# A change to a kernel

A Trainium2 kernel in raw Bass. Each change is traced through the code before it is run; then its result is given, and at the end why.

## The inputs

From the reference program:

~~~python
kernel_name = 'mk_vit_tower_cls_d2_tok_img256_r4_4430fb'
~~~

The reference program's inputs, by name, type and shape:

~~~text
x: float32 [32, 1, 224, 224]
cls_tok: float32 [1, 1, 64]
L0_tok_W: float32 [64, 49]
L0_tok_b: float32 [64]
L0_tok_pos: float32 [1, 1024, 64]
L0_attn_wq: float32 [64, 64]
L0_attn_wk: float32 [64, 64]
L0_attn_wv: float32 [64, 64]
L0_attn_wa: float32 [64, 128]
L0_attn_wg: float32 [64, 64]
L0_attn_wo: float32 [64, 64]
L0_attn_gn_weight: float32 [64]
L0_attn_gn_bias: float32 [64]
L0_attn_bias: float32 [64]
L0_ffn_attention_mask: float32 [8, 1, 1, 1024]
L0_ffn_wr: float32 [64, 1]
L0_ffn_br: float32 [1]
L0_ffn_w1: float32 [64, 256]
L0_ffn_b1: float32 [256]
L0_ffn_w2: float32 [256, 64]
L0_ffn_b2: float32 [64]
L1_attn_W_ih: float32 [64, 64]
L1_attn_W_hh: float32 [64, 64]
L1_attn_b_ih: float32 [64]
L1_attn_b_hh: float32 [64]
L1_ffn_ln1_w: float32 [64]
L1_ffn_ln2_w: float32 [64]
L1_ffn_wq: float32 [64, 64]
L1_ffn_wk: float32 [32, 64]
L1_ffn_wv: float32 [32, 64]
L1_ffn_wo: float32 [64, 64]
L1_ffn_router_w: float32 [8, 64]
L1_ffn_w1: float32 [8, 170, 64]
L1_ffn_w2: float32 [8, 64, 170]
L1_ffn_w3: float32 [8, 170, 64]
~~~

## The kernel

This version passes the check below. Parts that the changes do not touch are left out, as marked.

~~~python
import numpy as np
import concourse.bass as bass
from concourse import mybir
from contextlib import ExitStack
F32 = mybir.dt.float32
BF16 = mybir.dt.bfloat16
ALU = mybir.AluOpType
ACT = mybir.ActivationFunctionType
AX = mybir.AxisListType
B = 32
D = 64
T = 1025
CH = 257
HP = 2 * CH
TP = 2 * HP
PD = 49
KSEL = 511
NH, NKV, HD = 4, 2, 16
TB, NTB = 114, 9
SB, NSB = 128, 8
TC, NTC = 342, 3
TQ = TC * NTC
NE, HID = 8, 170
NTL = -(-NE * HID // 128)
RB = 103
# ... lines 26 to 29 left out
NT = len(TERMS)
class Place:
# ... lines 32 to 35 left out
    def sb(self, ctx, name, shape, dt=F32):
        return ctx.enter_context(self.nc.sbuf_tensor(name, shape, dt))
    def ps(self, ctx, name, shape, dt=F32):
        return ctx.enter_context(self.nc.psum_tensor(name, shape, dt))
    def sem(self, name):
        self.used.append(self.sems.enter_context(self.nc.semaphore(name)))
        return self.used[-1]
# ... lines 43 to 46 left out
            def _(sp):
                for s in used:
                    sp.sem_clear(s)
# ... lines 50 to 53 left out
def mm2(nc, out, lhsT, rhs, start=True, stop=True):
    for c in range(2):
        last = nc.tensor.matmul(out[:, c, 0:CH], lhsT, rhs[:, c, :], start=start, stop=stop)
    return last
# ... lines 58 to 70 left out
        def _(sp):
            for dst, src in dmas:
                sp.dma_start(dst, src).then_inc(ready, 16)
            sp.wait_ge(ready, 16 * len(dmas))
def embed_phase(nc, P, A, H):
    with ExitStack() as c:
# ... lines 77 to 86 left out
        with nc.Block() as block:
            @block.sync
            def _(sp):
                with sp.Fori(0, B // 2) as j:
                    for k in range(2):
                        i = 2 * j + k
                        sp.wait_ge(patch_free, i + 1)
                        sp.dma_start(patch[k][:], patches[:, i, :, :]).then_inc(patch_ready[k], 16)
            @block.tensor
            def _(pe):
                pe.sem_inc(patch_free, 2)
                with pe.Fori(0, B // 2) as j:
                    for k in range(2):
                        i = 2 * j + k
                        pe.wait_ge(patch_ready[k], 16 * j + 16)
                        pe.wait_ge(emb_free, i + 1)
                        last = mm2(nc, emb[k], wtok[:], patch[k])
                        last.then_inc(emb_ready, 1)
                        pe.wait_ge(emb_ready, i + 1)
                        pe.sem_inc(patch_free, 1)
            @block.vector
            def _(dve):
                nc.vector.tensor_scalar(pos[0:64, 1:HP], pos[0:64, 1:HP], tokb[0:64, 0:1], None, ALU.add)
                nc.vector.tensor_scalar(pos[64:128, :], pos[64:128, :], tokb[64:128, 0:1], None,
                                        ALU.add).then_inc(posb_ready, 1)
                dve.wait_ge(posb_ready, 1)
                dve.sem_inc(emb_free, 2)
                pos2 = pos[:].rearrange("p (c n) -> p c n", c=2)
                with dve.Fori(0, B // 2) as j:
                    for k in range(2):
                        i = 2 * j + k
                        dve.wait_ge(emb_ready, i + 1)
                        nc.vector.tensor_tensor(H[:, i, :, :], emb[k][:, :, 0:CH], pos2,
                                                ALU.add).then_inc(emb_free, 1)
def norm_phase(nc, P, name, cst, src, dst, eps, centre, spill=None):
    with ExitStack() as c:
        sq = [P.sb(c, f"{name}_sq{k}", [128, 2, CH]) for k in range(2)]
        lg = [P.sb(c, f"{name}_lg{k}", [128, 2, CH]) for k in range(2)]
        rs = [P.sb(c, f"{name}_rs{k}", [128, 2, CH]) for k in range(2)]
        cen = [P.ps(c, f"{name}_cen{k}", [128, 2, 512]) for k in range(2)]
# ... lines 127 to 182 stand in the diff
        gnb, ab = P.sb(c, "gate_gnb", [128, 1]), P.sb(c, "gate_ab", [128, 1])
        sl = [P.sb(c, f"gate_sl{k}", [128, 2, CH]) for k in range(2)]
        g = [P.ps(c, f"gate_g{k}", [128, 2, 512]) for k in range(2)]
        y = [P.ps(c, f"gate_y{k}", [128, 2, 512]) for k in range(2)]
        load_phase(nc, P, [(wg[:], A["wg"]), (wo[:], A["wo"]), (gnb[:], A["gnb"]), (ab[:], A["attn_b"])], "gate")
        wo_scaled, g_ready, silu_ready = (P.sem(f"gate_{x}") for x in ("wo_scaled", "g_ready", "silu_ready"))
        y_ready, y_added = P.sem("gate_y_ready"), P.sem("gate_y_added")
        with nc.Block() as block:
            @block.tensor
            def _(pe):
                pe.wait_ge(wo_scaled, 1)
                with pe.Fori(0, B // 2) as j:
                    for k in range(2):
                        i = 2 * j + k
                        pe.wait_ge(y_added, i + 1)
                        mm2(nc, g[k], wg[:], XN[:, i, :, :]).then_inc(g_ready, 1)
                    for k in range(2):
                        i = 2 * j + k
                        pe.wait_ge(silu_ready, i + 1)
                        mm2(nc, y[k], wo[:], sl[k]).then_inc(y_ready, 1)
            @block.scalar
            def _(act):
                act.preload_act_table_set("silu_and_others")
                with act.Fori(0, B // 2) as j:
                    for k in range(2):
                        i = 2 * j + k
                        act.wait_ge(g_ready, i + 1)
                        nc.scalar.activation(sl[k][:], g[k][:, :, 0:CH], ACT.Silu).then_inc(silu_ready, 1)
            @block.vector
            def _(dve):
                nc.vector.tensor_scalar(wo[:], wo[:], gnb[:, 0:1], None, ALU.mult).then_inc(wo_scaled, 1)
                dve.sem_inc(y_added, 2)
                with dve.Fori(0, B // 2) as j:
                    for k in range(2):
                        i = 2 * j + k
                        dve.wait_ge(y_ready, i + 1)
                        nc.vector.scalar_tensor_tensor(H[:, i, :, :], y[k][:, :, 0:CH], ab[:, 0:1], H[:, i, :, :],
                                                       ALU.add, ALU.add).then_inc(y_added, 1)
def token_weight_phase(nc, P, A, XN, wr_rows):
    with ExitStack() as c:
# ... lines 223 to 227 left out
        stored = [P.sem(f"wr_stored{k}") for k in range(2)]
        with nc.Block() as block:
            @block.tensor
            def _(pe):
                with pe.Fori(0, B // 2) as j:
                    for k in range(2):
                        i = 2 * j + k
                        pe.wait_ge(w_copied, i + 1)
                        mm2(nc, w[k], wr[:], XN[:, i, :, :]).then_inc(w_ready, 1)
            @block.scalar
            def _(act):
                act.sem_inc(w_copied, 2)
                for k in range(2):
                    act.sem_inc(stored[k], 32)
                with act.Fori(0, B // 2) as j:
                    for k in range(2):
                        i = 2 * j + k
                        act.wait_ge(w_ready, i + 1)
                        act.wait_ge(stored[k], 32 * j + 32)
                        nc.scalar.activation(row[k][:], w[k][:, :, 0:CH], ACT.Identity,
                                             bias=br[:, 0:1]).then_inc(w_copied, 1)
# ... lines 249 to 260 left out
def top_phase(nc, P, wr_rows, sel_rows):
    with ExitStack() as c:
        w = P.sb(c, "top_w", [B, TP])
        left = P.sb(c, "top_left", [B, T + 1])
        most = P.sb(c, "top_most", [B, 8])
        loaded, step, stored = P.sem("top_loaded"), P.sem("top_step"), P.sem("top_stored")
# ... lines 267 to 269 left out
            def _(sp):
                sp.dma_start(w[:], wr_rows.rearrange("b h n -> b (h n)")).then_inc(loaded, 16)
                sp.wait_ge(step, 2 + 128 + 3)
                sp.dma_start(sel_rows.rearrange("b h n -> b (h n)"), w[:]).then_inc(stored, 16)
                sp.wait_ge(stored, 16)
# ... lines 275 to 289 left out
def mlp_phase(nc, P, A, H, XN, sel_rows):
    with ExitStack() as c:
# ... lines 292 to 302 left out
        with nc.Block() as block:
            @block.sync
            def _(sp):
                with sp.Fori(0, B // 2) as j:
                    for k in range(2):
                        i = 2 * j + k
                        sp.wait_ge(y_read, i + 1)
                        for h in range(2):
                            sp.dma_start(sel[k][64 * h:64 * h + 64, :, :].rearrange("p c n -> p (c n)"),
                                         sel_rows[bass.ds(i, 1), h, :].broadcast_to([64, HP]))\
                                .then_inc(sel_ready[k], 16)
# ... lines 314 to 329 left out
            def _(act):
                act.preload_act_table_set("gelu_apprx_tanh_and_others")
                act.sem_inc(gelu_ready, 2)
                with act.Fori(0, B // 2) as j:
                    for k in range(2):
                        i = 2 * j + k
                        for m in range(4):
                            act.wait_ge(u_ready, 4 * i + m + 1)
                            nc.scalar.activation(act_out[k][:, m, :, :], u[m % 2][:, :, 0:CH], ACT.Gelu_apprx_tanh,
                                                 bias=b1[:, m:m + 1]).then_inc(gelu_ready, 1)
            @block.gpsimd
            def _(pool):
                with pool.Fori(0, B // 2) as j:
                    for k in range(2):
                        i = 2 * j + k
                        nc.gpsimd.tensor_tensor(H[:, i, :, :], H[:, i, :, :], XN[:, i, :, :], op=ALU.add)\
                            .then_inc(r_ready, 1)
# ... lines 347 to 364 left out
def rnn_phase(nc, P, A, H, XN):
    with ExitStack() as c:
# ... lines 367 to 373 left out
        with nc.Block() as block:
            @block.tensor
            def _(pe):
                with pe.Fori(0, B // 2) as j:
                    for k in range(2):
                        i = 2 * j + k
                        for q in range(2):
                            nc.tensor.matmul(z[k][:, q, 0:CH], wih[:], XN[:, i, q, :], start=True, stop=False)
                        for q in range(2):
                            pe.wait_ge(tanh_done[q], i + 1)
                            nc.tensor.matmul(z[k][:, q, 0:CH], whh[:], hid[1 - k][:, q, :], start=False, stop=True)\
                                .then_inc(z_ready[q], 1)
# ... lines 386 to 398 left out
            def _(dve):
# ... lines 400 to 403 left out
                with dve.Fori(0, B // 2) as j:
                    for k in range(2):
# ... lines 406 to 408 left out
                        nc.vector.tensor_tensor(H[:, i, :, :], H[:, i, :, :], hid[k][:], ALU.add).then_inc(added, 1)
def qkv_phase(nc, P, A, HN, cst, parts_d, va_d):
    NQK = (NH + NKV) * HD
    with ExitStack() as c:
        wq = P.sb(c, "wqkv", [128, 2, 2, 128])
        ln1 = P.sb(c, "ln1", [128, 1])
        cos, sin = P.sb(c, "cos", [NQK, TP]), P.sb(c, "sin", [NQK, TP])
        qc = [P.sb(c, f"qc{k}", [NQK, TP]) for k in range(2)]
        qs = [P.sb(c, f"qs{k}", [NQK, TP]) for k in range(2)]
        r1 = [P.sb(c, f"r1_{k}", [NQK, TP]) for k in range(2)]
        part = [P.sb(c, f"part{k}", [NQK, 3, TP], BF16) for k in range(2)]
        vt = [P.sb(c, f"vt{k}", [128, TP]) for k in range(2)]
        va = [P.sb(c, f"va{k}", [128, NTB, NH, 32]) for k in range(2)]
        plain = [P.ps(c, f"plain{h}", [128, 2, 512]) for h in range(2)]
        turned = [P.ps(c, f"turned{h}", [128, 512]) for h in range(2)]
        vtp = [P.ps(c, f"vtp{h}", [128, 512]) for h in range(2)]
        load_phase(nc, P, [(wq[:].rearrange("p a b m -> p (a b m)"), A["wqkv"]), (ln1[:], A["ln1"]),
                           (cos[:], A["cos"]), (sin[:], A["sin"])], "qkv")
        w_scaled, ones_set = P.sem("qkv_w_scaled"), P.sem("va_ones")
        plain_ready, turned_ready = P.sem("plain_ready"), P.sem("turned_ready")
        cos_done, sin_done, v_copied = P.sem("cos_done"), P.sem("sin_done"), P.sem("v_copied")
        sum_done, p1_done, d1_done, p2_done, p3_done = (P.sem(x) for x in ("qk_sum", "part1", "rest1", "part2", "part3"))
        v_turned, va_done = P.sem("v_turned"), P.sem("va_done")
        stored = [P.sem(f"qkv_stored{k}") for k in range(2)]
        passed = P.sem("qkv_passed")
        with nc.Block() as block:
            @block.vector
            def _(dve):
                nc.vector.tensor_scalar(wq[:], wq[:], ln1[:, 0:1], None, ALU.mult).then_inc(w_scaled, 1)
                for k in range(2):
                    nc.vector.memset(va[k][:, :, :, HD:32], 1.0).then_inc(ones_set, 1)
                    nc.vector.memset(va[k][:, NTB - 1, :, 0:HD], 0.0).then_inc(ones_set, 1)
                dve.wait_ge(ones_set, 4)
# ... lines 442 to 481 stand in the diff
                with pe.Fori(0, B // 2) as j:
                    for k in range(2):
                        i = 2 * j + k
                        for h in range(2):
                            pe.wait_ge(cos_done, 2 * i + h + 1)
                            pe.wait_ge(v_copied, 2 * i + h + 1)
                            mm2(nc, plain[h], wq[:, h, 0, :], HN[:, i, :, :]).then_inc(plain_ready, 1)
                            for q in range(2):
                                pe.wait_ge(sin_done, 4 * i + 2 * h + q + 1)
                                nc.tensor.matmul(turned[q][0:NQK, 0:CH], wq[:, h, 1, 0:NQK], HN[:, i, q, :],
                                                 start=True, stop=True).then_inc(turned_ready, 1)
                        pe.wait_ge(v_copied, 2 * i + 4)
                        wait_alone(pe, va_done, i + 1, passed)
                        for b in range(NTB):
                            n = min(128, TP - 128 * b)
                            last = nc.tensor.transpose(vtp[k][0:n, 32 * b:32 * b + 32],
                                                       vt[k][96:128, 128 * b:128 * b + n],
                                                       cst["ident"][96:128, 96:128])
                        last.then_inc(v_turned, 1)
# ... lines 501 to 520 stand in the diff
                pool.sem_inc(p3_done, 2)
                with pool.Fori(0, B // 2) as j:
                    for k in range(2):
                        i = 2 * j + k
                        pool.wait_ge(p1_done, i + 1)
                        pool.wait_ge(p3_done, i + 1)
                        nc.gpsimd.tensor_tensor(r1[k][:], qc[k][:], part[k][:, 0, :], op=ALU.subtract)\
                            .then_inc(d1_done, 1)
            @block.sync
            def _(sp):
                for k in range(2):
                    sp.sem_inc(stored[k], 64)
                with sp.Fori(0, B // 2) as j:
                    for k in range(2):
                        i = 2 * j + k
                        sp.wait_ge(va_done, i + 3)
                        sp.dma_start(va_d[bass.ds(i, 1), :, :].rearrange("a p n -> (a p) n"),
                                     va[k][:].rearrange("p b h d -> p (b h d)")).then_inc(stored[k], 16)
                        for m, done in enumerate((p1_done, p2_done, p3_done)):
                            sp.wait_ge(done, i + (3 if m == 2 else 1))
                            sp.dma_start(parts_d[bass.ds(i, 1), m, :, :].rearrange("a p n -> (a p) n"),
                                         part[k][:, m, :]).then_inc(stored[k], 16)
                for k in range(2):
                    sp.wait_ge(stored[k], 64 * (B // 2) + 64)
def load_stacks(sp, parts_d, i, Q, K, arrived):
    for n, (a, b) in enumerate(TERMS):
        sp.dma_start(Q[HD * n:HD * n + HD, :, :],
                     parts_d[bass.ds(i, 1), a, 0:NH * HD, :].rearrange("z (h d) t -> d (z h) t", d=HD))\
            .then_inc(arrived, 16)
        sp.dma_start(K[HD * n:HD * n + HD, :, :],
                     parts_d[bass.ds(i, 1), b, NH * HD:(NH + NKV) * HD, :].rearrange("z (h d) t -> d (z h) t", d=HD))\
            .then_inc(arrived, 16)
def attention_phase(nc, P, A, XN, H, parts_d, va_d, cst):
    NR = HD * NT + 2
    NMX = 2 * NH * NTB
    with ExitStack() as c:
        Q = [P.sb(c, f"aq{k}", [NR, NH, TP], BF16) for k in range(3)]
        K = [P.sb(c, f"ak{k}", [NR, NKV, TP], BF16) for k in range(3)]
# ... lines 559 to 564 stand in the diff
        nm = P.sb(c, "nm", [TB, 2, NH, NTB])
        nmh = P.sb(c, "nmh", [TB, NH, NTB], BF16)
        nmT = [P.sb(c, f"nmT{k}", [NMX, TB], BF16) for k in range(2)]
        free = H[:].rearrange("p b c n -> p (b c n)")
        at = [0]
# ... lines 570 to 572 left out
        V = [carve(NTB * NH * 32).rearrange("p (b n) -> p b n", b=NTB) for _ in range(2)]
        prob = [carve(NH * TC).rearrange("p (h n) -> p h n", h=NH) for _ in range(3)]
        yv, rec, yn, lden = ([carve(TC) for _ in range(2)] for _ in range(4))
        ps = [P.ps(c, f"att_ps{n}", [128, 2, 512]) for n in range(2)]
        mp = [P.ps(c, f"att_mp{n}", [128, 512]) for n in range(2)]
        av = [P.ps(c, f"att_av{n}", [128, 512]) for n in range(2)]
        load_phase(nc, P, [(mask1f[:], A["mask1"]), (mask2f[:], A["mask2"]), (wo[:], A["attn_wo"]),
                           (sel[:], A["attn_sel"])], "att")
        set_up = P.sem("att_set_up")
# ... lines 582 to 587 stand in the diff
                nc.vector.tensor_copy(mask2[:], mask2f[:]).then_inc(set_up, 1)
        stacks_in = [P.sem(f"att_stacks_in{k}") for k in range(3)]
        rest_in = [P.sem(f"att_rest_in{k}") for k in range(2)]
        scored, expd, summed = P.sem("att_scored"), P.sem("att_exp"), P.sem("att_summed")
        mscored, reduced, joined = P.sem("att_mscored"), P.sem("att_reduced"), P.sem("att_joined")
        hi, lo, turned, nm_copied = (P.sem(f"att_{x}") for x in ("hi", "lo", "turned", "nm_copied"))
        y_copied, den_ready, rec_done, y_normed = (P.sem(f"att_{x}") for x in ("y_copied", "den_ready", "rec_done", "y_normed"))
        ln_done, rec_ready, newton = (P.sem(f"att_{x}") for x in ("ln_done", "rec_ready", "newton"))
        o_ready, o_added, passed = P.sem("att_o_ready"), P.sem("att_o_added"), P.sem("att_passed")
        units = []
        for t in range(NTB):
            n = 1 if t < 4 else 2 if t < 8 else 3
            w = TB * (t + 1) // n
            units += [(t, h, z, w * z, w) for h in range(NH) for z in range(n)]
        NU = len(units)
        pieces = [(q, s, max(SB * s, TC * q)) for q in range(NTC) for s in range(NSB + 1) if SB * s < TC * (q + 1)]
        NPC = len(pieces)
# ... lines 605 to 611 stand in the diff
                for u in (2 * p, 2 * p + 1):
                    out.append(("s", u))
                    while not last and m < NU and u >= FIRST_M + m * (LAST_M - FIRST_M) // NU:
                        out.append(("m", m))
                        m += 1
                    if not last and u == LAST_M:
                        out.append(("j", 0))
                    if not last and u == LAST_M + 2:
                        out.append(("t", 0))
                out.append(("w", p - 1))
                for q in range(NTC):
                    if p == ends[q - 1] + 2 if q else p == 1:
# ... lines 624 to 630 stand in the diff
            return out
        MAIN, TAIL = steps(False), steps(True)
        slots = {id(x): [e for e in x if e[0] in "sto"] for x in (MAIN, TAIL)}
        assert len(slots[id(MAIN)]) % 2 == 0 and NU % 2 == 0
        def keys(s):
            return SB if s < NSB else 1
        def every_image(run, before):
            before()
            run(0, 0, 0, 0, 0, MAIN, True)
            with run.eng.Fori(0, (B - 2) // 6) as j:
                for z in range(1, 7):
                    run(6 * j + z, z % 2, 3 * j + z // 2, z % 3, 2 * j + z // 3, MAIN, False)
            run(B - 1, (B - 1) % 2, (B - 1) // 2, (B - 1) % 3, (B - 1) // 3, TAIL, False)
        with nc.Block() as block:
            @block.sync
            def _(sp):
                def load(x, g):
                    load_stacks(sp, parts_d, x, Q[g], K[g], stacks_in[g])
                def rows(x, b, g):
# ... lines 650 to 652 left out
                    for a in range(2):
                        for h in range(NH):
                            r = NTB * (NH * a + h)
                            sp.dma_start(Q[g][HD * NT + a:HD * NT + a + 1, h, 0:TB * NTB].rearrange("p (t n) -> p t n", n=TB),
                                         nmT[b][r:r + NTB, :]).then_inc(rest_in[b], 16)
# ... lines 658 to 673 left out
            def _(pe):
                def top_unit(n, x, g, wait):
# ... lines 676 to 680 left out
                    last = nc.tensor.matmul(slot[0:TB, 0:w], Q[g][0:HD * NT, h, TB * t:TB * t + TB],
                                            K[g][0:HD * NT, h // 2, s:s + w], start=True, stop=not edge)
                    if edge:
                        last = nc.tensor.matmul(slot[0:TB, w - TB:w], cst["ident16"][0:TB, 0:TB],
# ... lines 685 to 695 left out
                def image(i, b, half, g, third, order, first):
                    mine = slots[id(order)]
                    def slot_free(n):
                        kind, what = mine[n - 2] if n >= 2 else slots[id(MAIN)][n - 2]
# ... lines 700 to 706 left out
                    def score(slot, u):
                        q, s, t0 = pieces[u // 2]
                        kv, w, m = u % 2, TC * (q + 1) - t0, keys(s)
                        for z in range(2):
                            a, e = t0 - SB * s, min(SB, TC * (q + 1) - SB * s)
                            edge = a < SB and s < NSB
                            last = nc.tensor.matmul(slot[0:m, z, 0:w], K[g][:, kv, SB * s:SB * s + m],
                                                    Q[g][:, 2 * kv + z, t0:t0 + w], start=True, stop=not edge)
                            if edge:
                                last = nc.tensor.matmul(slot[0:m, z, 0:e - a], cst["ident16"], mask2[:, a:e],
                                                        start=False, stop=True)
                        last.then_inc(scored, 1)
                    def weigh(p):
# ... lines 720 to 726 left out
                        for h in range(NH):
                            last = nc.tensor.matmul(av[x][32 * h:32 * h + 32, t0 - TC * q:TC],
# ... lines 729 to 735 left out
                    def project(slot, q):
                        x, t0 = (NTC * b + q) % 2, TC * (q % NTC)
                        pe.wait_ge(y_normed, NTC * i + q + 3)
                        for hf in range(2):
                            a, e = max(t0, HP * hf), min(t0 + TC, HP * hf + HP)
                            if a < e:
                                last = nc.tensor.matmul(slot[64 * hf:64 * hf + 64, 0, a - t0:e - t0],
# ... lines 743 to 772 left out
            def _(act):
                act.preload_act_table_set("natural_log_exp_and_others")
                def image(i, b, half, g, third, order, first):
                    n = 0
                    for kind, u in order:
# ... lines 778 to 784 left out
                        if kind == "s":
                            q, s, t0 = pieces[u // 2]
                            kv, w, m = u % 2, TC * (q + 1) - t0, keys(s)
                            act.wait_ge(scored, NEX * i + u + 1)
                            if kv == 0:
                                act.wait_ge(summed, NPC * i + u // 2 + 1)
                            nc.scalar.activation(prob[(u // 2) % 3][0:m, 2 * kv:2 * kv + 2, 0:w],
                                                 ps[n % 2][0:m, :, 0:w], ACT.Exp, scale=0.25).then_inc(expd, 1)
                        n += kind in "sto"
                image.eng = act
                every_image(image, lambda: act.sem_inc(expd, NEX))
            @block.vector
            def _(dve):
# ... lines 798 to 807 left out
                def join(x):
# ... lines 809 to 814 left out
                    nc.vector.tensor_scalar(nmh[:], mT, -1.0, None, ALU.mult).then_inc(hi, 1)
                    dve.wait_ge(hi, 2 * x + 1)
                    nc.vector.tensor_copy(nm[:, 0, :, :], nmh[:]).then_inc(hi, 1)
                    nc.vector.scalar_tensor_tensor(nm[:, 1, :, :], mT, -1.0, nmh[:], ALU.mult, ALU.subtract)\
                        .then_inc(lo, 1)
                def copy_turned(slot, x, b):
                    dve.wait_ge(turned, x + 1)
                    nc.vector.tensor_copy(nmT[b][:], slot[0:NMX, 0, 0:TB]).then_inc(nm_copied, 1)
# ... lines 823 to 829 stand in the diff
                    join(0)
                    copy_turned(ps[1], 0, 0)
                def image(i, b, half, g, third, order, first):
                    n = 0
                    for kind, what in order:
                        slot = ps[n % 2]
                        n += kind in "sto"
                        if first and kind in "wdro" and what < 0:
                            continue
                        if kind == "m":
                            reduce(what, i + 1)
                        elif kind == "j":
                            join(i + 1)
                        elif kind == "t":
                            copy_turned(slot, i + 1, 1 - b)
                        elif kind == "w" and what % NPC in ends:
                            q = pieces[what][0] if what >= 0 else -1
                            x = (NTC * b + q) % 2
                            dve.wait_ge(summed, NPC * i + what + 1 + 3)
                            dve.wait_ge(y_normed, NTC * i + q + 1)
                            nc.vector.tensor_copy(yv[x], av[x][:, 0:TC]).then_inc(y_copied, 1)
                        elif kind == "r":
# ... lines 852 to 863 stand in the diff
                            flatx = XN[:, img, :, :].rearrange("p c n -> p (c n)")
                            for hf in range(2):
                                a, e = max(t0, HP * hf), min(t0 + TC, HP * hf + HP)
                                if a < e:
                                    r, cs = slice(64 * hf, 64 * hf + 64), slice(a - HP * hf, e - HP * hf)
                                    last = nc.vector.tensor_tensor(flatx[r, cs], flatx[r, cs],
                                                                   slot[r, 0, a - t0:e - t0], ALU.add)
                            last.then_inc(o_added, 1)
# ... lines 872 to 877 stand in the diff
    with ExitStack() as c:
        rw, ln2 = P.sb(c, "rw", [128, E2]), P.sb(c, "ln2r", [128, 1])
        lg = [P.sb(c, f"lg{k}", [E2, NB_ * RB]) for k in range(2)]
        LT = P.sb(c, "LT", [RB, B, NB_ * E2])
        load_phase(nc, P, [(rw[:], A["rw"]), (ln2[:], A["ln2"])], "router")
        w_scaled, lg_ready, lg_copied, turned, lt_copied = (P.sem(f"rt_{x}") for x in
                                                            ("w_scaled", "lg_ready", "lg_copied", "turned", "lt_copied"))
        passed = P.sem("rt_passed")
        with ExitStack() as cc:
            lp = [P.ps(cc, f"rt_lp{k}", [E2, 2, 512]) for k in range(2)]
            tp = [P.ps(cc, f"rt_tp{k}", [RB, 512]) for k in range(2)]
            with nc.Block() as block:
                @block.vector
                def _(dve):
                    nc.vector.tensor_scalar(rw[:], rw[:], ln2[:, 0:1], None, ALU.mult).then_inc(w_scaled, 1)
                    for k in range(2):
                        nc.vector.memset(lg[k][:, HP:NB_ * RB], 0.0).then_inc(lg_copied, 1)
                    dve.sem_inc(lt_copied, 2)
                    with dve.Fori(0, B // 2) as j:
                        for k in range(2):
# ... lines 898 to 900 left out
                            nc.vector.tensor_copy(lg[k][:, 0:HP].rearrange("p (c n) -> p c n", c=2),
                                                  lp[k][:, :, 0:CH]).then_inc(lg_copied, 1)
                @block.tensor
                def _(pe):
                    pe.wait_ge(w_scaled, 1)
                    with pe.Fori(0, B // 2) as j:
                        for k in range(2):
                            i = 2 * j + k
                            pe.wait_ge(lg_copied, i + 1)
                            mm2(nc, lp[k], rw[:], FL[:, i, :, :]).then_inc(lg_ready, 1)
                        for k in range(2):
# ... lines 912 to 914 left out
                            for b in range(NB_):
                                last = nc.tensor.transpose(tp[k][:, E2 * b:E2 * b + E2], lg[k][:, RB * b:RB * b + RB],
# ... lines 917 to 919 left out
                def _(act):
                    with act.Fori(0, B // 2) as j:
                        for k in range(2):
                            i = 2 * j + k
                            act.wait_ge(turned, i + 1)
                            nc.scalar.activation(LT[:, i, :], tp[k][:, 0:NB_ * E2], ACT.Copy).then_inc(lt_copied, 1)
# ... lines 926 to 940 left out
                def _(act):
                    act.preload_act_table_set("exp_and_others")
                    act.wait_ge(e_ready, 1)
                    nc.scalar.activation(pr, pr, ACT.Exp).then_inc(e_done, 1)
# ... lines 945 to 981 left out
            staged, turned2, copied, stored = (P.sem(f"we_{x}") for x in ("staged", "turned", "copied", "stored"))
# ... lines 983 to 985 left out
                def _(act):
                    with act.Fori(0, B // 2) as j:
                        for k in range(2):
                            i = 2 * j + k
                            act.wait_ge(copied, i + 1)
                            nc.scalar.activation(st[:, k, :], LT[:, i, :], ACT.Copy).then_inc(staged, 1)
                @block.tensor
                def _(pe):
                    with pe.Fori(0, B // 2) as j:
                        for k in range(2):
                            i = 2 * j + k
                            pe.wait_ge(staged, i + 1)
                            nc.tensor.transpose(wp[k][:], st[:, k, :], cst["ident"][0:RB, 0:RB]).then_inc(turned2, 1)
                @block.vector
                def _(dve):
                    dve.sem_inc(copied, 2)
                    with dve.Fori(0, B // 2) as j:
                        for k in range(2):
                            i = 2 * j + k
                            dve.wait_ge(turned2, i + 1)
                            nc.vector.tensor_copy(WT[:, i, :], wp[k][:]).then_inc(copied, 1)
                    dve.wait_ge(copied, B + 2)
                    cut(nc, cut_done, dve, WT[:], parts[:, 0], rest[:], parts[:, 1], parts[:, 2], 0)
                @block.sync
                def _(sp):
                    for a, n in ((0, 1), (1, 3), (2, 4)):
                        sp.wait_ge(cut_done, n)
                        for b in range(NB_):
                            sp.dma_start(we_d[a, :, :, RB * b:RB * b + RB], parts[E2 * b:E2 * b + E2, a, :, :])\
                                .then_inc(stored, 16)
                    sp.wait_ge(stored, 16 * 3 * NB_)
# ... lines 1017 to 1057 left out
        stored = [P.sem(f"ex_stored{n}") for n in range(2)]
# ... lines 1059 to 1115 left out
                        def second(t, q):
                            if q == 0:
                                pe.wait_ge(weighted, NU * i + 2 * t + 2 + 4)
                                if t == 0:
                                    pe.wait_ge(y_read, i + 1)
                            for h in range(2):
                                last = nc.tensor.matmul(y[64 * h:64 * h + 64, q, 0:CH], w2[:, t, :],
                                                        hu[2 * (t % 2) + h][:, q, :], start=t == 0, stop=t == NTL - 1)
                            if q == 1:
                                last.then_inc(down, 1)
# ... lines 1126 to 1188 left out
        P = Place(nc)
        H = P.sb(ctx, "H", [128, B, 2, CH])
        XN = P.sb(ctx, "XN", [128, B, 2, CH])
        ident, centre, average = (P.sb(ctx, n, [128, 128]) for n in ("ident", "centre", "average"))
        ident16 = P.sb(ctx, "ident16", [128, 128], BF16)
        cst = {"ident": ident, "centre": centre[:], "average": average[:], "ident16": ident16[:]}
# ... lines 1195 to 1205 left out
            def _(dve):
                nc.vector.tensor_copy(ident16[:], ident[:]).then_inc(ident_cast, 1)
# ... lines 1208 to 1273 left out
    both = np.stack([wqkv, wqkv[:, turn]], 1)
# ... lines 1275 to 1300 left out
    r["cos"] = np.tile(np.cos(ang), (NH + NKV, 1)).astype(np.float32)
    r["sin"] = np.tile(np.sin(ang) * sign, (NH + NKV, 1)).astype(np.float32)
# ... lines 1303 to 1327 left out
~~~

## The check

Each version is built for the chip and then run in the instruction-level simulator with its race detector on. The run must end, and the outputs must be finite and agree with the reference within bounds. A version can fail by a data race, a semaphore race, a deadlock, NaN or inf, wrong values, a read of memory that it has not written, or a refusal by the build. The simulator fills memory that was never written with NaN and refuses most reads of bytes that still belong to an earlier tile. The race detector takes semaphore waits and drains, with what follows from them, as order. Queue order serves between TensorE's matmuls and transposes, except in the row-tile case below; on another engine it does not order a compute instruction's write after an earlier compute instruction's read, whatever the distance. It also counts as data races, when nothing orders them, two engines on one PSUM bank and 32-partition quadrant, reads included; two matmuls from different row tiles of one tiling mode into one bank and quadrant; and two Pool instructions in which different Q7 cores both read or both write the same 16 partitions, the cores being counted from each operand's start partition. A wait on an engine's compute instruction covers its earlier compute instructions. Most reads of SBUF or PSUM bytes last written under another tensor's name are refused, padding included.

## Change 1, to the kernel above

~~~diff
--- before.py
+++ after.py
@@ -127,56 +127,66 @@
         var = [P.ps(c, f"{name}_var{k}", [128, 2, 512]) for k in range(2)]
         centred, squared, var_ready = (P.sem(f"{name}_{x}") for x in ("centred", "squared", "var_ready"))
         var_read, rstd_ready, normed = (P.sem(f"{name}_{x}") for x in ("var_read", "rstd_ready", "normed"))
-        spilled = P.sem(f"{name}_spilled")
+        spilled, copied = P.sem(f"{name}_spilled"), P.sem(f"{name}_copied")
         with nc.Block() as block:
             if spill is not None:
                 @block.sync
                 def _(sp):
                     sp.dma_start(spill, src[:].rearrange("p b c n -> p (b c n)")).then_inc(spilled, 16)
                     sp.wait_ge(spilled, 16)
+            def staged(eng, first, second):
+                first(0, 0)
+                with eng.Fori(0, B // 2 - 1) as j:
+                    for k in range(2):
+                        first(2 * j + k + 1, 1 - k)
+                        second(2 * j + k, k)
+                first(B - 1, 1)
+                second(B - 2, 0)
+                second(B - 1, 1)
             @block.tensor
             def _(pe):
-                with pe.Fori(0, B // 2) as j:
+                def centre_it(i, k):
                     if centre:
-                        for k in range(2):
-                            i = 2 * j + k
-                            pe.wait_ge(normed, i + 1)
-                            mm2(nc, cen[k], cst["centre"], src[:, i, :, :]).then_inc(centred, 1)
-                    for k in range(2):
-                        i = 2 * j + k
-                        pe.wait_ge(squared, i + 1)
-                        pe.wait_ge(var_read, i + 1)
-                        mm2(nc, var[k], cst["average"], sq[k]).then_inc(var_ready, 1)
+                        pe.wait_ge(copied, i + 1)
+                        mm2(nc, cen[k], cst["centre"], src[:, i, :, :]).then_inc(centred, 1)
+                def variance(i, k):
+                    pe.wait_ge(squared, i + 3)
+                    pe.wait_ge(var_read, i + 1)
+                    mm2(nc, var[k], cst["average"], sq[k]).then_inc(var_ready, 1)
+                staged(pe, centre_it, variance)
             @block.scalar
             def _(act):
+                def square(i, k):
+                    if centre:
+                        act.wait_ge(copied, i + 3)
+                        nc.scalar.activation(sq[k][:], dst[:, i, :, :], ACT.Square).then_inc(squared, 1)
+                def root(i, k):
+                    act.wait_ge(var_ready, i + 1)
+                    nc.scalar.activation(lg[k][:], var[k][:, :, 0:CH], ACT.Ln, bias=eps).then_inc(var_read, 1)
+                    act.wait_ge(var_read, i + 3)
+                    act.wait_ge(normed, i + 1)
+                    nc.scalar.activation(rs[k][:], lg[k][:], ACT.Exp, scale=-0.5).then_inc(rstd_ready, 1)
                 act.preload_act_table_set("natural_log_exp_and_others")
                 act.sem_inc(var_read, 2)
-                with act.Fori(0, B // 2) as j:
-                    for k in range(2):
-                        i = 2 * j + k
-                        if centre:
-                            act.wait_ge(centred, i + 1)
-                            nc.scalar.activation(sq[k][:], cen[k][:, :, 0:CH], ACT.Square).then_inc(squared, 1)
-                        else:
-                            nc.scalar.activation(sq[k][:], src[:, i, :, :], ACT.Square).then_inc(squared, 1)
-                    for k in range(2):
-                        i = 2 * j + k
-                        act.wait_ge(var_ready, i + 1)
-                        nc.scalar.activation(lg[k][:], var[k][:, :, 0:CH], ACT.Ln, bias=eps).then_inc(var_read, 1)
-                    for k in range(2):
-                        i = 2 * j + k
-                        act.wait_ge(var_read, i + 3)
-                        act.wait_ge(normed, i + 1)
-                        nc.scalar.activation(rs[k][:], lg[k][:], ACT.Exp, scale=-0.5).then_inc(rstd_ready, 1)
+                staged(act, square, root)
             @block.vector
             def _(dve):
+                def take(i, k):
+                    if centre:
+                        dve.wait_ge(centred, i + 1)
+                        nc.vector.tensor_copy(dst[:, i, :, :], cen[k][:, :, 0:CH]).then_inc(copied, 1)
+                    else:
+                        dve.wait_ge(normed, i + 1)
+                        nc.vector.tensor_tensor(sq[k][:], src[:, i, :, :], src[:, i, :, :], ALU.mult)\
+                            .then_inc(squared, 1)
+                def scale(i, k):
+                    dve.wait_ge(rstd_ready, i + 1)
+                    left = (dst if centre else src)[:, i, :, :]
+                    nc.vector.tensor_tensor(dst[:, i, :, :], left, rs[k][:], ALU.mult).then_inc(normed, 1)
                 dve.sem_inc(normed, 2)
-                with dve.Fori(0, B // 2) as j:
-                    for k in range(2):
-                        i = 2 * j + k
-                        dve.wait_ge(rstd_ready, i + 1)
-                        left = cen[k][:, :, 0:CH] if centre else src[:, i, :, :]
-                        nc.vector.tensor_tensor(dst[:, i, :, :], left, rs[k][:], ALU.mult).then_inc(normed, 1)
+                dve.sem_inc(squared, 2)
+                dve.sem_inc(copied, 2)
+                staged(dve, take, scale)
 def gate_phase(nc, P, A, H, XN):
     with ExitStack() as c:
         wg, wo = P.sb(c, "gate_wg", [128, 128]), P.sb(c, "gate_wo", [128, 128])
@@ -442,40 +452,50 @@
                 dve.sem_inc(cos_done, 2)
                 dve.sem_inc(sin_done, 2)
                 dve.sem_inc(va_done, 2)
-                with dve.Fori(0, B // 2) as j:
-                    for k in range(2):
-                        i = 2 * j + k
-                        for h in range(2):
-                            for q in range(2):
-                                s = slice(HP * h + CH * q, HP * h + CH * q + CH)
-                                if q == 0:
-                                    dve.wait_ge(plain_ready, 2 * i + h + 1)
-                                    if h == 0:
-                                        dve.wait_ge(p3_done, i + 1)
-                                    last = nc.vector.tensor_tensor(
-                                        qc[k][:, HP * h:HP * h + HP].rearrange("p (c n) -> p c n", c=2),
-                                        plain[h][0:NQK, :, 0:CH],
-                                        cos[:, HP * h:HP * h + HP].rearrange("p (c n) -> p c n", c=2), ALU.mult)
-                                    last.then_inc(cos_done, 1)
-                                dve.wait_ge(turned_ready, 4 * i + 2 * h + q + 1)
-                                nc.vector.tensor_tensor(qs[k][:, s], turned[q][0:NQK, 0:CH], sin[:, s],
-                                                        ALU.mult).then_inc(sin_done, 1)
-                        dve.wait_ge(v_turned, i + 1)
-                        dve.wait_ge(stored[k], 64 * j + 64)
-                        vv = vtp[k][:, 0:NSB * 32].rearrange("p (b g d) -> p b g d", b=NSB, g=NKV)
-                        for r in range(2):
-                            nc.vector.tensor_copy(
-                                va[k][:, 0:NSB, r:NH:2, 0:HD], vv)
-                            last = nc.vector.tensor_copy(
-                                va[k][0:4, NSB, r:NH:2, 0:HD],
-                                vtp[k][0:4, NSB * 32:NTB * 32].rearrange("p (g d) -> p g d", g=NKV))
-                        last.then_inc(va_done, 1)
-                        dve.wait_ge(cos_done, 2 * i + 4)
-                        dve.wait_ge(sin_done, 4 * i + 6)
-                        nc.vector.tensor_tensor(qc[k][:], qc[k][:], qs[k][:], ALU.add).then_inc(sum_done, 1)
-                        dve.wait_ge(p2_done, i + 1)
-                        nc.vector.tensor_tensor(part[k][:, 2, :], r1[k][:], part[k][:, 1, :],
-                                                ALU.subtract).then_inc(p3_done, 1)
+                def turn_parts(i, j, k):
+                    for h in range(2):
+                        for q in range(2):
+                            s = slice(HP * h + CH * q, HP * h + CH * q + CH)
+                            if q == 0:
+                                dve.wait_ge(plain_ready, 2 * i + h + 1)
+                                if h == 0:
+                                    dve.wait_ge(p3_done, i + 1)
+                                nc.vector.tensor_tensor(
+                                    qc[k][:, HP * h:HP * h + HP].rearrange("p (c n) -> p c n", c=2),
+                                    plain[h][0:NQK, :, 0:CH],
+                                    cos[:, HP * h:HP * h + HP].rearrange("p (c n) -> p c n", c=2),
+                                    ALU.mult).then_inc(cos_done, 1)
+                            dve.wait_ge(turned_ready, 4 * i + 2 * h + q + 1)
+                            nc.vector.tensor_tensor(qs[k][:, s], turned[q][0:NQK, 0:CH], sin[:, s],
+                                                    ALU.mult).then_inc(sin_done, 1)
+                    dve.wait_ge(cos_done, 2 * i + 4)
+                    dve.wait_ge(sin_done, 4 * i + 6)
+                    nc.vector.tensor_tensor(qc[k][:], qc[k][:], qs[k][:], ALU.add).then_inc(sum_done, 1)
+                def third_part(i, k):
+                    dve.wait_ge(p2_done, i + 1)
+                    nc.vector.tensor_tensor(part[k][:, 2, :], r1[k][:], part[k][:, 1, :],
+                                            ALU.subtract).then_inc(p3_done, 1)
+                def copy_v(i, j, k):
+                    dve.wait_ge(v_turned, i + 1)
+                    dve.wait_ge(stored[k], 64 * j + 64)
+                    vv = vtp[k][:, 0:NSB * 32].rearrange("p (b g d) -> p b g d", b=NSB, g=NKV)
+                    for r in range(2):
+                        nc.vector.tensor_copy(va[k][:, 0:NSB, r:NH:2, 0:HD], vv)
+                        last = nc.vector.tensor_copy(
+                            va[k][0:4, NSB, r:NH:2, 0:HD],
+                            vtp[k][0:4, NSB * 32:NTB * 32].rearrange("p (g d) -> p g d", g=NKV))
+                    last.then_inc(va_done, 1)
+                def image(i, j, k):
+                    turn_parts(i, j, k)
+                    third_part(i - 1, 1 - k)
+                    copy_v(i, j, k)
+                turn_parts(0, 0, 0)
+                copy_v(0, 0, 0)
+                with dve.Fori(0, B // 2 - 1) as j:
+                    image(2 * j + 1, j, 1)
+                    image(2 * j + 2, j + 1, 0)
+                image(B - 1, B // 2 - 1, 1)
+                third_part(B - 1, 1)
             @block.tensor
             def _(pe):
                 pe.wait_ge(w_scaled, 1)
@@ -501,20 +521,31 @@
             @block.scalar
             def _(act):
                 act.sem_inc(v_copied, 2)
-                with act.Fori(0, B // 2) as j:
-                    for k in range(2):
-                        i = 2 * j + k
-                        for h in range(2):
-                            act.wait_ge(plain_ready, 2 * i + h + 1)
-                            act.wait_ge(va_done, i + 1)
-                            nc.scalar.activation(
-                                vt[k][96:128, HP * h:HP * h + HP].rearrange("p (c n) -> p c n", c=2),
-                                plain[h][96:128, :, 0:CH], ACT.Copy).then_inc(v_copied, 1)
-                        act.wait_ge(sum_done, i + 1)
-                        act.wait_ge(stored[k], 64 * j + 64)
-                        nc.scalar.activation(part[k][:, 0, :], qc[k][:], ACT.Copy).then_inc(p1_done, 1)
-                        act.wait_ge(d1_done, i + 3)
-                        nc.scalar.activation(part[k][:, 1, :], r1[k][:], ACT.Copy).then_inc(p2_done, 1)
+                def copy_v(i, k):
+                    for h in range(2):
+                        act.wait_ge(plain_ready, 2 * i + h + 1)
+                        act.wait_ge(va_done, i + 1)
+                        nc.scalar.activation(
+                            vt[k][96:128, HP * h:HP * h + HP].rearrange("p (c n) -> p c n", c=2),
+                            plain[h][96:128, :, 0:CH], ACT.Copy).then_inc(v_copied, 1)
+                def first_part(i, j, k):
+                    act.wait_ge(sum_done, i + 1)
+                    act.wait_ge(stored[k], 64 * j + 64)
+                    nc.scalar.activation(part[k][:, 0, :], qc[k][:], ACT.Copy).then_inc(p1_done, 1)
+                def second_part(i, k):
+                    act.wait_ge(d1_done, i + 3)
+                    nc.scalar.activation(part[k][:, 1, :], r1[k][:], ACT.Copy).then_inc(p2_done, 1)
+                def image(i, j, k):
+                    copy_v(i, k)
+                    second_part(i - 1, 1 - k)
+                    first_part(i, j, k)
+                copy_v(0, 0)
+                first_part(0, 0, 0)
+                with act.Fori(0, B // 2 - 1) as j:
+                    image(2 * j + 1, j, 1)
+                    image(2 * j + 2, j + 1, 0)
+                image(B - 1, B // 2 - 1, 1)
+                second_part(B - 1, 1)
             @block.gpsimd
             def _(pool):
                 pool.sem_inc(d1_done, 2)
@@ -559,6 +590,7 @@
         mask1, mask2 = P.sb(c, "mask1", [TB, TB], BF16), P.sb(c, "mask2", [128, 128], BF16)
         mask1f, mask2f = P.sb(c, "mask1f", [TB, TB]), P.sb(c, "mask2f", [128, 128])
         wo, sel = P.sb(c, "attn_wo", [128, D]), P.sb(c, "attn_sel", [128, 128])
+        two = P.sb(c, "two", [128, TC])
         mx = P.sb(c, "mx", [TB, NTB, NH])
         m2 = P.sb(c, "mx2", [TB, 4, NH, 2])
         m3 = P.sb(c, "mx3", [TB, NH * 3])
@@ -582,6 +614,7 @@
         with nc.Block() as block:
             @block.vector
             def _(dve):
+                nc.vector.memset(two[:], 2.0).then_inc(set_up, 1)
                 for k in range(3):
                     nc.vector.memset(K[k][HD * NT:NR, :, :], 1.0).then_inc(set_up, 1)
                 nc.vector.tensor_copy(mask1[:], mask1f[:]).then_inc(set_up, 1)
@@ -605,7 +638,7 @@
         NEX = 2 * NPC
         ends = [max(p for p in range(NPC) if pieces[p][0] == q) for q in range(NTC)]
         S_IN, R_IN = 16 * 2 * NT, 16 * (2 * NH + 1)
-        FIRST_M, LAST_M = 1, NEX - 11
+        FIRST_M, LAST_M = 1, NEX - 15
         def steps(last):
             out, m = [], 0
             for p in range(NPC):
@@ -624,7 +657,7 @@
                         out.append(("d", q - 1))
                     if p == ends[q - 1] + 3 if q else p == 2:
                         out.append(("r", q - 1))
-                    if p == ends[q - 1] + 4 if q else p == 3:
+                    if p == ends[q - 1] + 5 if q else p == 4:
                         out.append(("o", q - 1))
             if last:
                 out += [("w", NPC - 1), ("d", NTC - 1), ("r", NTC - 1), ("o", NTC - 1)]
@@ -823,7 +856,6 @@
                 def before():
                     dve.sem_inc(summed, 3)
                     dve.sem_inc(rec_done, 2)
-                    dve.sem_inc(y_normed, 2)
                     dve.sem_inc(o_added, NTC)
                     for n in range(NU):
                         reduce(n, 0)
@@ -852,12 +884,6 @@
                             x = (NTC * b + what) % 2
                             dve.wait_ge(rec_ready, NTC * i + what + 1)
                             nc.vector.tensor_tensor(lden[x], rec[x], av[x][:, 0:TC], ALU.mult).then_inc(rec_done, 1)
-                            dve.wait_ge(rec_done, NTC * i + what + 3)
-                            nc.vector.scalar_tensor_tensor(rec[x], lden[x], -2.0, rec[x], ALU.add, ALU.mult)\
-                                .then_inc(newton, 1)
-                            dve.wait_ge(newton, NTC * i + what + 1)
-                            nc.vector.scalar_tensor_tensor(yn[x], rec[x], -1.0, yv[x], ALU.mult, ALU.mult)\
-                                .then_inc(y_normed, 1)
                         elif kind == "o":
                             dve.wait_ge(o_ready, NTC * i + what + 1)
                             img, t0 = (i if what >= 0 else i - 1), TC * (what % NTC)
@@ -872,6 +898,19 @@
                 image.eng = dve
                 every_image(image, before)
                 dve.wait_ge(o_added, NTC * B + NTC)
+            @block.gpsimd
+            def _(pool):
+                def image(i, b, half, g, third, order, first):
+                    for kind, q in order:
+                        if kind == "r" and not (first and q < 0):
+                            x = (NTC * b + q) % 2
+                            pool.wait_ge(rec_done, NTC * i + q + 3)
+                            nc.gpsimd.tensor_tensor(lden[x], two[:], lden[x], op=ALU.subtract).then_inc(newton, 1)
+                            nc.gpsimd.tensor_tensor(rec[x], rec[x], yv[x], op=ALU.mult).then_inc(newton, 1)
+                            pool.wait_ge(newton, 2 * (NTC * i + q) + 2)
+                            nc.gpsimd.tensor_tensor(yn[x], rec[x], lden[x], op=ALU.mult).then_inc(y_normed, 1)
+                image.eng = pool
+                every_image(image, lambda: pool.sem_inc(y_normed, 2))
 def router_phase(nc, P, A, FL, cst, we_d):
     E2 = 2 * NE
     NB_ = 5
~~~

### Trace

1. Hunks in order.
- Norm phase: new semaphore `copied`, pipelined order `staged`; `cen` (4 banks) is copied to `dst`, the square comes from `dst` (ACT) or `src` (DVE), and `squared` starts at 2.
- qkv vector: `turn_parts`, `third_part` of the previous image, then `copy_v`. Buffers `qc`, `qs`, `part`, `va`; same semaphores.
- qkv scalar: `copy_v`, `second_part` of the previous image, `first_part`.
- Attention: new tile `two` [128, 342] fp32 with a memset on `set_up`; `LAST_M` is `NEX - 15`; "o" moves one to two pieces from "r"; `y_normed` start count leaves DVE.
- Attention "r": DVE keeps only `lden`; Pool does the rest on `lden`, `rec`, `yv`, `yn`, with `newton` counting two per step.

2. Norm, `staged` indices. B=32: first(0); j=0 gives first(1,1), second(0,0), first(2,0), second(1,1); j=14 gives first(29), second(28), first(30), second(29); then first(31), second(30), second(31). Each image runs once with k = i mod 2.

3. Norm, centred. Can PE overwrite `cen[k]` early? `pe.wait_ge(copied, i + 1)`: for i=2 it needs 3, which is the initial 2 plus take(0). ACT's `copied >= i + 3` is 2 plus i+1 copies, so the square reads finished data. PE's `squared >= i + 3` is likewise exact.
`squared` mixes DVE's 2 with ACT's increments. Could variance(0) be met without DVE's 2? ACT's square(0) waits `copied >= 3`, from a DVE copy issued after `dve.sem_inc(squared, 2)`, so DVE's increment comes first.

4. Norm, reuse. `sq[0]` is rewritten by square(2), after root(0) waited `var_ready >= 1`, so variance(0) has read it. `lg[0]`: Ln(2) follows Exp(0) on ACT, where queue order is insufficient; root(1) waited `var_read >= 4`, met only by Ln(1), which follows Exp(0), and that wait covers it. `rs[k]` is guarded by `normed >= i + 1`.
`scale` rewrites `dst` in place while ACT squared it: `rstd_ready >= i + 1` comes from an ACT instruction after square(i). `var[k]` is guarded by `var_read`. The last trip follows the same counts: scale(31) waits 32.

5. Norm, not centred. take(2) waits `normed >= 3`, so scale(0) finished, which followed Exp(0), Ln(0) and variance(0); `sq[0]` is free. PE's `squared >= 3` is then 2 plus take(0), all DVE. Stall check for both forms: take(0), take(1) need no root; variance(0) follows them; root(0) and scale(0) follow that. No cycle.

6. qkv vector, counts. `cos_done >= 2*i + 4` is 2+2(i+1); `sin_done >= 4*i + 6` is 2+4(i+1). For i=2, turn_parts waits `p3_done >= 3`: 2 plus third_part(0), which ran in image(1), so this does not wait on a later instruction of its own queue. That completion also covers sum(0)'s read of `qs[0]`, and through `p2_done` and `d1_done` the reads of `qc[0]` on ACT and Pool.
third_part(i) no longer follows a `stored` wait in its own function. Can it overwrite `part[k][:, 2]` while image i-2's DMA reads it? copy_v(i) waited `stored[k] >= 64 * j + 64` on DVE beforehand; for i=2, j=1 that is 128, initial 64 plus four DMAs. Closed by order of copy_v(i) before third_part(i).

7. qkv scalar and cycles. ACT image(i): copy_v(i) needs plain(i) and `va_done >= i + 1`, that is DVE copy_v(i-2). second_part(i-1) needs Pool's d1(i-1), which needs first_part(i-1), already issued, and third_part(i-3). DVE's third_part(i-1) needs second_part(i-1), behind ACT copy_v(i), which needs PE's plain(i); that needs only turn_parts(i-1) and, for the second half, `sin_done` from turn_parts(i), earlier on DVE. DVE copy_v(i) needs the transposes, which need ACT copy_v(i).
Does SP close a loop? SP's last store of image i waits third_part(i) in DVE image(i+1), whose copy_v waits for stores of image i-1 only. No loop. ACT's `part[k][:, 1]` write follows first_part(i), which waited `stored[k]`. The tail issues second_part(31), third_part(31); SP's final 64*16+64 is reached.
ACT reads plain partitions 96:128 while DVE reads 0:96: different quadrants, not a collision by the Trainium skill's PSUM page.

8. Attention order. Pieces per q are 3, 6, 9, so NPC=18, NEX=36, ends=[2, 8, 17]. NU is (4+8+3)*4=60. With LAST_M=21, unit 59 needs u >= 1+59*20//60=20, so all units precede ("j",0) at u=21; ("t",0) is at 23. "r" for -1, 0, 1 falls at p=2, 5, 11, "o" at p=4, 7, 13, all below 18. MAIN has 36+1+3=40 slots, still even. In image 0, "o" -1 is skipped after s8, s9; the next score's slot has s9 two back, and its Exp completion covers s8's on ACT. The body of `slot_free` is left out, but it reads kinds from the same list.

9. `two` and `set_up`. The memset is in the setup block, ahead of the block with Pool, so it is written under its own name before any read. No printed line waits a `set_up` count; the setup block's printed body ends at the mask2 copy. The 1368 bytes are small: H and XN take 131584, the printed attention tiles and constants about 42 KB, well below the 208 KiB or so usable on the SBUF page.

10. Pool arithmetic and legality. Old: yn = -((lden-2)*rec)*yv = (2-lden)*rec*yv. New: lden=2-lden, rec=rec*yv, yn=rec*lden: the same value. All operands are SBUF, and the printed tiles start at partition 0, so the cores match. In the "r" step `av` in PSUM is still read only by DVE.
The third instruction reads the results of two earlier Pool ones; is queue order being relied on? With N=3i+q, `newton >= 2*N + 2` is exactly all increments through this step, so no.

11. Pool against other engines. `rec_done >= N + 3` is 2+N+1, so DVE's read of `rec` and write of `lden` have finished before Pool writes either. `yv` was copied earlier on DVE. Reuse of `yv[x]`: `dve.wait_ge(y_normed, NTC * i + q + 1)` needs Pool step N-2 complete. ACT's next writes of `lden[x]` and `rec[x]` are left out; their denominator depends on that `yv` copy, so the printed wait stands behind them.
Can Pool overwrite `yn[x]` while PE projects N-2? DVE passes "o"(N-2), with its `o_ready` wait, before "r"(N): o(-1) at p=4 against r(1) at p=11, o(0) at 7 against r(2) in the next image, o(1) at 13 against the next image's r(0). `rec_done(N)` carries that order to Pool.

12. `y_normed` start and stall. Pool adds the 2 and all later increments; one engine owns the semaphore. PE's project waits N+3, Pool step N, which waits DVE "r"(N), earlier in every list than "o"(N). The tail lists w, d, r, o in that order, so it ends.

13. Every printed change closes. The riskiest new access is Pool's work on `rec`, `lden` and `yn`; `pool.wait_ge(rec_done, NTC * i + q + 3)`, the `newton` wait and DVE's `y_normed` wait close it. Left-out attention waits are the remaining uncertainty. The forecast is that the version passes.

Verdict before the run: it passes the check (chance of passing: 86 in 100).

### Result

The version passed the check.

## Why change 1 passed

A near version failed with a data race:

~~~text
PsumBankConflict: PSUM bank conflict (core 0): Activation READ(n1_cen0) and the earlier DVE READ(n1_cen0) both use PSUM bank 0, partitions 0-31, and nothing orders them: the earlier instruction is DVE instruction #36 and engine Activation is only synchronized with DVE instructions through #35.
Prior Instruction I-367 : DVE TensorCopy wait:S[n1_centred]>=1 out=[dt.float32@XN_set:[[16448, 128], [1, 514]]] in=[dt.float32@n1_cen0_set:[[1024, 128], [512, 2], [1, 257]]]  update:S[n1_copied]++1
[cut]
~~~

From that version to this one:

~~~diff
--- before.py
+++ after.py
@@ -148,5 +148,4 @@
                 def centre_it(i, k):
                     if centre:
-                        pe.wait_ge(squared, i + 1)
                         pe.wait_ge(copied, i + 1)
                         mm2(nc, cen[k], cst["centre"], src[:, i, :, :]).then_inc(centred, 1)
@@ -160,6 +159,6 @@
                 def square(i, k):
                     if centre:
-                        act.wait_ge(centred, i + 1)
-                        nc.scalar.activation(sq[k][:], cen[k][:, :, 0:CH], ACT.Square).then_inc(squared, 1)
+                        act.wait_ge(copied, i + 3)
+                        nc.scalar.activation(sq[k][:], dst[:, i, :, :], ACT.Square).then_inc(squared, 1)
                 def root(i, k):
                     act.wait_ge(var_ready, i + 1)
@@ -183,6 +182,4 @@
                 def scale(i, k):
                     dve.wait_ge(rstd_ready, i + 1)
-                    if centre:
-                        dve.wait_ge(copied, i + 3)
                     left = (dst if centre else src)[:, i, :, :]
                     nc.vector.tensor_tensor(dst[:, i, :, :], left, rs[k][:], ALU.mult).then_inc(normed, 1)
@@ -911,5 +908,5 @@
                             nc.gpsimd.tensor_tensor(lden[x], two[:], lden[x], op=ALU.subtract).then_inc(newton, 1)
                             nc.gpsimd.tensor_tensor(rec[x], rec[x], yv[x], op=ALU.mult).then_inc(newton, 1)
-                            pool.wait_ge(newton, 2 * (NTC * i + q) + 4)
+                            pool.wait_ge(newton, 2 * (NTC * i + q) + 2)
                             nc.gpsimd.tensor_tensor(yn[x], rec[x], lden[x], op=ALU.mult).then_inc(y_normed, 1)
                 image.eng = pool
~~~

The easiest place to break was the centred norm, where two engines want the mean-free values in `cen`. In the near version, `act.wait_ge(centred, i + 1)` let ACT square `cen[k]` on the same signal that let DVE's `take` copy it. The message names this pair: Activation READ(n1_cen0) against the DVE TensorCopy waiting `S[n1_centred]>=1`, on bank 0, partitions 0-31, unordered.

The rule, in the check's text and the Trainium skill's PSUM page, is that two engines on one bank and quadrant conflict, reads included.

Here `act.wait_ge(copied, i + 3)` makes ACT wait for the copy. For i=0, `copied` starts at 2 and the copy makes it 3. `nc.scalar.activation(sq[k][:], dst[:, i, :, :], ACT.Square)` then reads SBUF, so only PE and DVE touch `cen`.

The two dropped waits lose nothing. PE may refill `cen[k]` after `pe.wait_ge(copied, i + 1)`, because ACT no longer reads it. `scale` needs no `copied` wait of its own, because `rstd_ready` follows the root, an ACT instruction issued after a square that had waited for the copy.

The `newton` line of that diff has nothing to do with the reported conflict. By the printed increments, two per step, step N of Pool brings `newton` only to 2N+2 before its third instruction, so the near version's wait for 2N+4 would not have been met.

That the old pair would collide on a chip was not run.

The trace in hindsight. The forecast was right. Step 3 decided it: `copied >= i + 3` and `copied >= i + 1` order ACT and PE after the copy. It never names the two-reader bank conflict that the wait prevents, and step 13 ranks Pool's work as riskiest instead.

Step 7 is false where plain(i) "needs only turn_parts(i-1)" and, for its second half, `sin_done`. PE also waits `v_copied >= 2*i + h + 1`, which needs 2i-1+h ACT copies, and it stands behind the transposes of image i-1. Nor does the second half need `sin_done` from turn_parts(i): the last `sin_done` wait ahead of it on PE is 4i+2, the initial 2 plus the four increments of each image through i-1. All of this is earlier work, so no cycle follows.

Steps 8, 9 and 11 leaned on left-out lines: the body of `slot_free`, any wait on `set_up`, and ACT's writes of `lden` and `rec`. The pass settles these doubts for the simulator only.

To carry over. When a pipelined change makes a second engine consume a matmul result, check whether both engines read the same PSUM bank and quadrant on one signal; a wait on the first engine's SBUF copy, and a read of that copy, removes the conflict.
